# A change to a kernel

A Trainium2 kernel in Tile for eight cores. Each change is traced through the code before it is run; then its result is given, and at the end why.

## The inputs

From the reference program:

~~~python
kernel_name = 'mk_xattn_ffn_d1_seqx_r4_284fc3'
~~~

The reference program's inputs, by name, type and shape, before any split over the cores:

~~~text
x: bfloat16 [8, 256, 256]
ctx_1024: bfloat16 [8, 120, 256]
L0_xattn_ln_m_g: bfloat16 [256]
L0_xattn_ln_m_b: bfloat16 [256]
L0_xattn_ln_l_g: bfloat16 [256]
L0_xattn_ln_l_b: bfloat16 [256]
L0_xattn_Wq: bfloat16 [256, 1024]
L0_xattn_Wkv: bfloat16 [256, 2048]
L0_xattn_Wout: bfloat16 [1024, 256]
L0_ffn_gate_w: bfloat16 [256, 8]
L0_ffn_w1: bfloat16 [8, 256, 1024]
L0_ffn_w3: bfloat16 [8, 256, 1024]
L0_ffn_w2: bfloat16 [8, 1024, 256]
~~~

## The kernel

This version passes the check below.

~~~python
from contextlib import ExitStack
from concourse import bass, mybir
from concourse.dve_ops import TENSOR_MUL_SAT
BF = mybir.dt.bfloat16
F32 = mybir.dt.float32
I32 = mybir.dt.int32
ALU = mybir.AluOpType
ACT = mybir.ActivationFunctionType
AX = mybir.AxisListType
EPS = 1e-5
E, CAP = 8, 256
FMAX = 3.4028234e38
SAFE_NORM2 = 320.0
def input_shard_spec():
    return {
        "x": (("core_a", "core_b", "hbm"), None, None),
        "ctx_1024": (("core_a", "core_b", "hbm"), None, None),
    }
def flat(ap):
    return ap.rearrange("p a b -> p (a b)")
def kernel(tc, ins, outs):
    nc = tc.nc
    ET = mybir.EngineType
    x, ctx = ins["x"], ins["ctx_1024"]
    wq, wkv, wo = ins["L0_xattn_Wq"], ins["L0_xattn_Wkv"], ins["L0_xattn_Wout"]
    gw, w1, w3, w2 = (ins["L0_ffn_" + n] for n in ("gate_w", "w1", "w3", "w2"))
    out = outs[0]
    with ExitStack() as st:
        cp = st.enter_context(tc.sbuf_pool(name="const", bufs=1))
        wp = st.enter_context(tc.sbuf_pool(name="work", bufs=2))
        sp = st.enter_context(tc.sbuf_pool(name="small", bufs=4))
        x_sb = cp.tile([128, 2, 256], BF, name="x_sb")
        ctx_sb = cp.tile([128, 256], BF, name="ctx_sb")
        gb = cp.tile([128, 4, 2], BF, name="gb")
        wq_sb = cp.tile([128, 2, 1024], BF, name="wq_sb")
        wkv_sb = cp.tile([128, 2, 2048], BF, name="wkv_sb")
        wo_sb = cp.tile([128, 8, 256], BF, name="wo_sb")
        gw_sb = cp.tile([128, 2, 8], BF, name="gw_sb")
        W1 = cp.tile([128, E, 2, 1024], BF, name="W1")
        W3 = cp.tile([128, E, 2, 1024], BF, name="W3")
        W2 = cp.tile([128, E, 8, 256], BF, name="W2")
        def ld(eng, o, i):
            eng.dma_start(out=o, in_=i)
        def vec(n):
            return ins["L0_xattn_" + n].rearrange("(p c) -> p c", c=2)
        def wcols(w, a, b):
            return w[:, a:b].rearrange("(p c) f -> p c f", c=2)
        ld(nc.sync, x_sb[:], x[0].rearrange("(p c) d -> p c d", c=2))
        ld(nc.scalar, ctx_sb[:120, :], ctx[0])
        ld(nc.sync, gb[:, 0, :], vec("ln_l_g"))
        ld(nc.scalar, gb[:, 2, :], vec("ln_m_g"))
        ld(nc.sync, gb[:, 1, :], vec("ln_l_b"))
        ld(nc.scalar, gb[:, 3, :], vec("ln_m_b"))
        for f in (0, 512):
            ld(nc.sync, wkv_sb[:, :, f : f + 512], wcols(wkv, f, f + 512))
            ld(nc.scalar, wq_sb[:, :, f : f + 512], wcols(wq, f, f + 512))
        for f in (1024, 1536):
            ld(nc.sync, wkv_sb[:, :, f : f + 512], wcols(wkv, f, f + 512))
        ld(nc.sync, gw_sb[:], gw.rearrange("(p c) e -> p c e", c=2))
        ld(nc.sync, wo_sb[:], wo.rearrange("(j p) d -> p j d", p=128))
        for e in range(E):
            ld(nc.sync, W1[:, e], w1[e].rearrange("(p c) f -> p c f", c=2))
            ld(nc.sync, W3[:, e], w3[e].rearrange("(p c) f -> p c f", c=2))
            ld(nc.sync, W2[:, e], w2[e].rearrange("(j p) d -> p j d", p=128))
        ones = cp.tile([128, 128], BF, name="ones")
        zeros = cp.tile([128, 512], BF, name="zeros")
        mhalf = cp.tile([128, 2], F32, name="mhalf")
        ident = cp.tile([128, 128], BF, name="ident")
        upper = cp.tile([128, 128], BF, name="upper")
        iota1 = cp.tile([128, CAP], BF, name="iota1")
        hsel = cp.tile([128, 2, 2], BF, name="hsel")
        nc.vector.memset(zeros[:], 0.0)
        nc.vector.memset(ones[:], 1.0)
        nc.vector.memset(mhalf[:], -0.5)
        nc.vector.memset(hsel[:], 0.0)
        nc.vector.memset(hsel[0:64, 0, 0:1], 64.0)
        nc.vector.memset(hsel[64:128, 0, 1:2], 64.0)
        nc.vector.memset(hsel[0:64, 1, 0:1], 1.0)
        nc.vector.memset(hsel[64:128, 1, 1:2], 1.0)
        nc.gpsimd.affine_select(out=ident[:], in_=ones[:], pattern=[[-1, 128]], compare_op=ALU.is_equal, fill=0.0, base=0, channel_multiplier=1)
        dum = cp.tile([1, 1], F32, name="dum")
        nc.vector.memset(dum[:], 0.0)
        nc.scalar.activation(dum[:], dum[:], ACT.Exp)
        kvT = cp.tile([128, 2, 376], BF, name="kvT")
        v_sb = cp.tile([128, 3, 16, 65], BF, name="v_sb")
        qT = cp.tile([128, 8, 256], BF, name="qT")
        kT = cp.tile([128, 8, 384], BF, name="kT")
        sq = cp.tile([128, 8, 640], BF, name="sq")
        x1 = cp.tile([128, 2, 256], F32, name="x1")
        def rsqrt(rs, mv, n, rows, a, b):
            nc.vector.tensor_scalar(rs[:rows, :n], mv[:rows, :n, 1], a, b, ALU.mult, ALU.add)
            nc.gpsimd.tensor_tensor(rs[:rows, :n], rs[:rows, :n], mhalf[:rows, :n], ALU.pow)
        def stats(mv_slice, src, rows):
            s6 = sp.tile([128, 6], F32, name="s6")
            nc.vector.bn_stats(s6[:rows], src)
            nc.vector.bn_aggr(mv_slice, s6[:rows])
        xh = cp.tile([128, 2, 256], BF, name="xh")
        ch = cp.tile([128, 256], BF, name="ch")
        mvx = sp.tile([128, 2, 2], F32, name="mvx")
        mvc = sp.tile([128, 1, 2], F32, name="mvc")
        rsx = sp.tile([128, 2], F32, name="rsx")
        rsc = sp.tile([128, 2], F32, name="rsc")
        for c in range(2):
            stats(mvx[:, c, :], x_sb[:, c, :], 128)
        rsqrt(rsx, mvx, 2, 128, 1.0 + EPS, EPS * EPS)
        stats(mvc[:120, 0, :], ctx_sb[:120, :], 120)
        rsqrt(rsc, mvc, 1, 120, 1.0, EPS)
        nc.gpsimd.memset(kT[:, :, 376:384], 0.0)
        nc.gpsimd.memset(v_sb[:, 0:2, :, 64:65], 1.0)
        nc.gpsimd.memset(v_sb[96:128, 2, :, :], 0.0)
        nc.gpsimd.memset(v_sb[0:96, 2, :, 64:65], 1.0)
        nc.gpsimd.memset(v_sb[96:120, 2, :, 64:65], 1.0)
        nc.gpsimd.affine_select(out=upper[:], in_=ones[:], pattern=[[1, 128]], compare_op=ALU.is_gt, fill=0.0, base=0, channel_multiplier=-1)
        nc.gpsimd.iota(iota1[:], pattern=[[1, CAP]], base=1, channel_multiplier=0, allow_small_or_imprecise_dtypes=True)
        for c in range(2):
            nc.vector.tensor_scalar(xh[:, c, :], x_sb[:, c, :], mvx[:, c, 0:1], rsx[:, c : c + 1], ALU.subtract, ALU.mult)
        nc.vector.tensor_scalar(ch[:120, :], ctx_sb[:120, :], mvc[:120, 0, 0:1], rsc[:120, 0:1], ALU.subtract, ALU.mult)
        flag = cp.tile([1, 1], I32, name="flag")
        gbf = cp.tile([128, 4, 2], F32, name="gbf")
        nc.vector.tensor_copy(gbf[:], gb[:])
        with tc.psum_pool(name="pS", bufs=2) as pS, tc.psum_pool(name="pJ", bufs=1) as pJ:
            acc = pJ.tile([128, 2, 256], F32, name="acc")
            for _ in range(14):
                nc.tensor.matmul(flat(acc[:]), zeros[:, :128], zeros[:], start=True, stop=False, skip_group_check=True)
            tps = []
            for dc in range(2):
                tp = pS.tile([128, 2, 1024], BF, name="S")
                tps.append(tp)
                for c in range(2):
                    nc.tensor.transpose(tp[:, 0, c * 128 : c * 128 + 128], xh[:, c, dc::2], ident[:])
            for dc in range(2):
                nc.tensor.transpose(tps[dc][:, 1, 0:120], ch[:120, dc::2], ident[:120, :120])
            nc.vector.tensor_scalar(kvT[:, 0, 0:256], tps[0][:, 0, 0:256], gbf[:, 0, 0:1], gbf[:, 1, 0:1], ALU.mult, ALU.add)
            nc.scalar.activation(kvT[:, 1, 0:256], tps[1][:, 0, 0:256], ACT.Identity, scale=gbf[:, 0, 1:2], bias=gbf[:, 1, 1:2])
            nc.vector.tensor_scalar(kvT[:, 0, 256:376], tps[0][:, 1, 0:120], gbf[:, 2, 0:1], gbf[:, 3, 0:1], ALU.mult, ALU.add)
            nc.scalar.activation(kvT[:, 1, 256:376], tps[1][:, 1, 0:120], ACT.Identity, scale=gbf[:, 2, 1:2], bias=gbf[:, 3, 1:2])
            pts, osb, aTs = {}, {}, {}
            def proj_q(hp):
                t = pJ.tile([128, 512], F32, name="J", bufs=2)
                for c in range(2):
                    nc.tensor.matmul(t[:, :256], wq_sb[:, c, hp * 128 : hp * 128 + 128], kvT[:, c, 0:256], start=c == 0, stop=c == 1)
                nc.scalar.activation(qT[:, hp, :], t[:, :256], ACT.Copy, scale=0.125)
                nc.gpsimd.tensor_tensor(sq[:, hp, 0:256], qT[:, hp, :], qT[:, hp, :], ALU.mult)
            def proj_k(hp):
                t = pJ.tile([128, 512], F32, name="J", bufs=2)
                for c in range(2):
                    nc.tensor.matmul(t[:, :376], wkv_sb[:, c, hp * 128 : hp * 128 + 128], kvT[:, c, :], start=c == 0, stop=c == 1)
                nc.vector.tensor_copy(kT[:, hp, 0:376], t[:, :376])
                nc.gpsimd.tensor_tensor(sq[:, hp, 256:640], kT[:, hp, :], kT[:, hp, :], ALU.mult)
            def vproj(hf, kc):
                n = 128 if kc < 2 else 120
                t = pJ.tile([128, 512], F32, name="J", bufs=2)
                for c in range(2):
                    nc.tensor.matmul(t[:n, :], kvT[:, c, kc * 128 : kc * 128 + n], wkv_sb[:, c, 1024 + hf * 512 : 1536 + hf * 512], start=c == 0, stop=c == 1)
                o, i = v_sb[:n, kc, 8 * hf : 8 * hf + 8, 0:64], t[:n].rearrange("p (h d) -> p h d", d=64)
                if kc == 1:
                    nc.scalar.activation(o, i, ACT.Copy)
                else:
                    nc.vector.tensor_copy(o, i)
            def scores_x(hp):
                pts[hp] = pt = wp.tile([128, 2, 3, 256], BF, name="pt", bufs=3)
                X = pS.tile([128, 2, 512], F32, name="S")
                for kc in range(2):
                    for h in range(2):
                        r = slice(64 * h, 64 * h + 64)
                        nc.tensor.matmul(X[:, h, kc * 256 : kc * 256 + 256], kT[r, hp, kc * 128 : kc * 128 + 128], qT[r, hp, :], start=True, stop=True)
                nc.scalar.activation(pt[:, :, 0:2, :].rearrange("p h k q -> p h (k q)"), X[:], ACT.Exp)
            def scores_y(hp):
                Y = pS.tile([128, 2, 512], F32, name="S")
                for h in range(2):
                    r = slice(64 * h, 64 * h + 64)
                    nc.tensor.matmul(Y[:, h, 0:256], kT[r, hp, 256:384], qT[r, hp, :], start=True, stop=True)
                nc.scalar.activation(pts[hp][:, :, 2, :], Y[:, :, 0:256], ACT.Exp)
            def av(hp):
                pt = pts[hp]
                O = pJ.tile([128, 2, 2, 65], F32, name="misc")
                for qc in range(2):
                    for h in range(2):
                        for kc in range(3):
                            nc.tensor.matmul(O[:, qc, h, :], pt[:, h, kc, qc * 128 : qc * 128 + 128], v_sb[:, kc, 2 * hp + h, :], start=kc == 0, stop=kc == 2)
                rd = sp.tile([128, 2, 2], F32, name="rd")
                nc.vector.reciprocal(rd[:], O[:, :, :, 64])
                osb[hp] = o_sb = wp.tile([128, 2, 2, 64], BF, name="o_sb")
                nc.vector.tensor_tensor(o_sb[:], O[:, :, :, 0:64], rd[:].unsqueeze(3).to_broadcast([128, 2, 2, 64]), ALU.mult)
            def turn(hp):
                at = pJ.tile([128, 2, 128], BF, name="misc")
                for qc in range(2):
                    nc.tensor.transpose(at[:, qc, :], osb[hp][:, qc].rearrange("p h d -> p (h d)"), ident[:])
                aTs[hp] = aT = wp.tile([128, 2, 128], BF, name="aT")
                nc.vector.tensor_copy(aT[:], at[:])
            def wout(hp):
                for qc in range(2):
                    nc.tensor.matmul(acc[:, qc, :], aTs[hp][:, qc, :], wo_sb[:, hp, :], start=False, stop=hp == 7, skip_group_check=True)
            def check():
                chk = pJ.tile([128, 8, 5, 2], F32, name="J", bufs=2)
                for hp in range(8):
                    for k in range(5):
                        nc.tensor.matmul(chk[:, hp, k, :], sq[:, hp, k * 128 : k * 128 + 128], hsel[:, 0 if k < 2 else 1, :], start=True, stop=True)
                cmx = sp.tile([128, 1], BF, name="cmx")
                nc.vector.tensor_reduce(cmx[:], chk[:].rearrange("p a b c -> p (a b c)"), AX.X, ALU.max)
                return cmx
            def check2(cmx):
                crow = pJ.tile([1, 128], F32, name="J", bufs=2)
                nc.tensor.matmul(crow[:], cmx[:], ident[:], start=True, stop=True)
                cm1 = sp.tile([1, 1], F32, name="cm1")
                nc.vector.tensor_reduce(cm1[:], crow[:], AX.X, ALU.max)
                nc.vector.tensor_scalar(flag[:], cm1[:], SAFE_NORM2, None, ALU.is_gt)
            with tc.manual_schedule(engines={ET.PE, ET.Activation, ET.DVE}):
                proj_k(0)
                proj_q(0)
                for i in range(8):
                    scores_x(i)
                    if i < 7:
                        proj_q(i + 1)
                    if i >= 2:
                        turn(i - 2)
                    if i < 7:
                        proj_k(i + 1)
                    scores_y(i)
                    if i >= 3:
                        wout(i - 3)
                    if i < 2:
                        for kc in range(3):
                            vproj(i, kc)
                    if i >= 1:
                        av(i - 1)
                turn(6)
                cmx = check()
                av(7)
                wout(5)
                check2(cmx)
                wout(6)
                turn(7)
                wout(7)
            for qc in range(2):
                nc.vector.tensor_tensor(x1[:, qc, :], acc[:, qc, :], x_sb[:, qc, :], ALU.add)
        fl = nc.values_load(flag[0:1, 0:1], engines=(ET.PE, ET.Activation, ET.DVE), min_val=0, max_val=1) if hasattr(nc, "values_load") else None
        with tc.If(fl != 0, preferred_fallthrough_block=False):
            with tc.psum_pool(name="fS", bufs=2) as fS, tc.psum_pool(name="fJ", bufs=1) as fJ:
                acc = fJ.tile([128, 2, 256], F32, name="acc")
                nc.tensor.matmul(flat(acc[:]), zeros[:, :128], zeros[:], start=True, stop=False, skip_group_check=True)
                Pm = wp.tile([128, 2, 384], BF, name="Pm")
                nc.vector.memset(Pm[:], 0.0)
                for hp in range(8):
                    o_sb = wp.tile([128, 2, 2, 64], BF, name="o_sb")
                    for qc in range(2):
                        S = fS.tile([128, 2, 512], F32, name="S")
                        for h in range(2):
                            r = slice(64 * h, 64 * h + 64)
                            nc.tensor.matmul(S[:, h, :376], qT[r, hp, qc * 128 : qc * 128 + 128], kT[r, hp, :376], start=True, stop=True)
                        nm = sp.tile([128, 2], F32, name="nm")
                        nc.vector.tensor_reduce(nm[:], S[:, :, :376], AX.X, ALU.max, negate=True)
                        for h in range(2):
                            nc.scalar.activation(Pm[:, h, :376], S[:, h, :376], ACT.Exp, bias=nm[:, h : h + 1])
                        ptp = fJ.tile([128, 2, 3, 128], BF, name="ptp")
                        for h in range(2):
                            for kc in range(3):
                                nc.tensor.transpose(ptp[:, h, kc, :], Pm[:, h, kc * 128 : kc * 128 + 128], ident[:])
                        pT = wp.tile([128, 2, 3, 128], BF, name="pT")
                        nc.vector.tensor_copy(pT[:], ptp[:])
                        O = fJ.tile([128, 2, 65], F32, name="misc")
                        for h in range(2):
                            for kc in range(3):
                                nc.tensor.matmul(O[:, h, :], pT[:, h, kc, :], v_sb[:, kc, 2 * hp + h, :], start=kc == 0, stop=kc == 2)
                        rd = sp.tile([128, 2], F32, name="rdf")
                        nc.vector.reciprocal(rd[:], O[:, :, 64])
                        nc.vector.tensor_tensor(o_sb[:, qc], O[:, :, 0:64], rd[:].unsqueeze(2).to_broadcast([128, 2, 64]), ALU.mult)
                    at = fJ.tile([128, 2, 128], BF, name="misc")
                    for qc in range(2):
                        nc.tensor.transpose(at[:, qc, :], o_sb[:, qc].rearrange("p h d -> p (h d)"), ident[:])
                    aT = wp.tile([128, 2, 128], BF, name="aT")
                    nc.vector.tensor_copy(aT[:], at[:])
                    for qc in range(2):
                        nc.tensor.matmul(acc[:, qc, :], aT[:, qc, :], wo_sb[:, hp, :], start=False, stop=hp == 7, skip_group_check=True)
                for qc in range(2):
                    nc.vector.tensor_tensor(x1[:, qc, :], acc[:, qc, :], x_sb[:, qc, :], ALU.add)
        h = cp.tile([128, 2, 256], BF, name="h")
        hT = cp.tile([128, 2, 256], BF, name="hT")
        mask = cp.tile([128, 2, 8], BF, name="mask")
        lsum = cp.tile([128, 2], F32, name="lsum")
        gate = cp.tile([128, 2, 8], F32, name="gate")
        gateb = cp.tile([128, 2, 8], BF, name="gateb")
        pm = cp.tile([128, 2, 8], F32, name="pm")
        cnt = cp.tile([1, 8], I32, name="cnt")
        oneh = cp.tile([128, 2, E, CAP], BF, name="oneh")
        gs = cp.tile([128, E, 2], F32, name="gs")
        xT = cp.tile([128, E, 2, CAP], BF, name="xT")
        hTb = [cp.tile([128, 8, CAP], BF, name=f"hTb{i}") for i in range(2)]
        for t in hTb:
            nc.gpsimd.memset(t[:], 0.0)
        mvh = sp.tile([128, 2, 2], F32, name="mvh")
        rsh = sp.tile([128, 2], F32, name="rsh")
        for qc in range(2):
            stats(mvh[:, qc, :], x1[:, qc, :], 128)
        rsqrt(rsh, mvh, 2, 128, 1.0, EPS)
        for qc in range(2):
            nc.vector.tensor_scalar(h[:, qc, :], x1[:, qc, :], mvh[:, qc, 0:1], rsh[:, qc : qc + 1], ALU.subtract, ALU.mult)
        nc.scalar.activation(dum[:], dum[:], ACT.Silu)
        res = cp.tile([128, 2, 256], BF, name="res")
        with tc.psum_pool(name="pH", bufs=2, reuse_waits="tile") as pH, tc.psum_pool(name="p1", bufs=1, reuse_waits="tile") as p1:
            tp = pH.tile([128, 2, 256], BF, name="h1")
            for qc in range(2):
                for dc in range(2):
                    nc.tensor.transpose(tp[:, dc, qc * 128 : qc * 128 + 128], h[:, qc, dc::2], ident[:])
            nc.vector.tensor_copy(hT[:, 0, :], tp[:, 0, :])
            nc.scalar.activation(hT[:, 1, :], tp[:, 1, :], ACT.Copy)
            lg = pH.tile([128, 2, 8], F32, name="h3")
            for qc in range(2):
                for dc in range(2):
                    nc.tensor.matmul(lg[:, qc, :], hT[:, dc, qc * 128 : qc * 128 + 128], gw_sb[:, dc, :], start=dc == 0, stop=dc == 1)
            for qc in range(2):
                m8 = sp.tile([128, 8], F32, name="m8")
                nc.vector.max(m8[:], lg[:, qc, :])
                nc.vector.tensor_scalar(mask[:, qc, :], lg[:, qc, :], m8[:, 1:2], None, ALU.is_ge)
                nc.vector.tensor_scalar(lsum[:, qc : qc + 1], m8[:, 0:1], m8[:, 1:2], -0.5, ALU.add, ALU.mult)
                nc.scalar.activation(gate[:, qc, :], lg[:, qc, :], ACT.Tanh, bias=lsum[:, qc : qc + 1])
            pos = pH.tile([128, 2, 8], F32, name="h1")
            cn = pH.tile([1, 8], F32, name="h3")
            nc.tensor.matmul(cn[:], ones[:, 0:1], mask[:, 0, :], start=True, stop=False)
            nc.tensor.matmul(cn[:], ones[:, 0:1], mask[:, 1, :], start=False, stop=True)
            nc.tensor.matmul(pos[:, 0, :], upper[:], mask[:, 0, :], start=True, stop=True)
            nc.tensor.matmul(pos[:, 1, :], ones[:], mask[:, 0, :], start=True, stop=False)
            nc.tensor.matmul(pos[:, 1, :], upper[:], mask[:, 1, :], start=False, stop=True)
            nc.vector.tensor_scalar(cnt[:], cn[:], 1.0, None, ALU.max)
            nc.vector.scalar_tensor_tensor(pm[:], pos[:], 1.0, mask[:], ALU.add, ALU.mult)
            for e in range(E):
                for qc in range(2):
                    nc.vector.tensor_scalar(oneh[:, qc, e, :], iota1[:], pm[:, qc, e : e + 1], None, ALU.is_equal)
            nc.vector.tensor_scalar(gateb[:], gate[:], 0.5, 0.5, ALU.mult, ALU.add)
            oacc = p1.tile([128, 2, 256], F32, name="oacc")
            nc.tensor.matmul(flat(oacc[:]), zeros[:, :128], zeros[:], start=True, stop=False, skip_group_check=True)
            ych = p1.tile([128, 2, 256], F32, name="y")
            sP, sPB, sA, sAP, sAB, sV, sVP = {}, {}, {}, {}, {}, {}, {}
            def shapes(e):
                src = cnt[0:1, e : e + 1]
                n = nc.tensor.value_load(src, min_val=1, max_val=256)
                b = ((n + 127) // 256) * 255 + 1
                sP[e], sPB[e] = nc.tensor.shape_register(2 * e), nc.tensor.shape_register(2 * e + 1)
                nc.tensor.move_shape([sP[e], sPB[e]], [[(1, n)], [(1, b)]])
                n = nc.scalar.value_load(src, min_val=1, max_val=256)
                b = ((n + 127) // 256) * 255 + 1
                sA[e], sAP[e], sAB[e] = (nc.scalar.shape_register(3 * e + i) for i in range(3))
                nc.scalar.move_shape([sA[e], sAP[e], sAB[e]], [[(1, n), (CAP, 2)], [(1, n), (n, 2)], [(1, b)]])
                n = nc.vector.value_load(src, min_val=1, max_val=256)
                sV[e], sVP[e] = nc.vector.shape_register(2 * e), nc.vector.shape_register(2 * e + 1)
                nc.vector.move_shape([sV[e], sVP[e]], [[(1, n), (CAP, 2)], [(1, n * 2)]])
            def gather(e):
                xg = p1.tile([128, 2, CAP], F32, name="xg")
                for dc in range(2):
                    for qc in range(2):
                        nc.tensor.matmul(xg[:, dc, :].shape_from_register(sP[e]), h[:, qc, dc::2], oneh[:, qc, e, :].shape_from_register(sP[e]), start=qc == 0, stop=qc == 1)
                nc.scalar.activation(xT[:, e].shape_from_register(sA[e]), xg[:].shape_from_register(sA[e]), ACT.Copy)
            def layer1(e, hb):
                for jj in range(4):
                    h1 = pH.tile([128, 2, CAP], F32, name="h1")
                    h3 = pH.tile([128, 2, CAP], F32, name="h3")
                    for w, t in ((W1, h1), (W3, h3)):
                        for j in range(2):
                            f0 = (2 * jj + j) * 128
                            for c in range(2):
                                nc.tensor.matmul(t[:, j, :].shape_from_register(sP[e]), w[:, e, c, f0 : f0 + 128], xT[:, e, c, :].shape_from_register(sP[e]), start=c == 0, stop=c == 1)
                    ab = wp.tile([128, 2 * CAP], BF, name="ab")
                    nc.scalar.activation(ab[:].rearrange("p (a b) -> p a b", a=2).shape_from_register(sAP[e]), h1[:].shape_from_register(sA[e]), ACT.Silu)
                    nc.vector.custom_op(TENSOR_MUL_SAT, out=hb[:, 2 * jj : 2 * jj + 2, :].shape_from_register(sV[e]), in0=h3[:].shape_from_register(sV[e]), in1=ab[:].shape_from_register(sVP[e]), s0=FMAX, s1=-FMAX)
            def slotmap(e):
                ct = p1.tile([128, 2, 2, 128], BF, name="ct")
                for blk in range(2):
                    for qc in range(2):
                        nc.tensor.transpose(ct[:, blk, qc, :], oneh[:, qc, e, blk * 128 : blk * 128 + 128], ident[:])
                C = wp.tile([128, 2, 2, 128], BF, name="C")
                nc.vector.tensor_copy(C[:], ct[:])
                return C
            def layer2(e, hb):
                for j in range(8):
                    nc.tensor.matmul(ych[:, 0, :], hb[:, j, 0:128], W2[:, e, j, :], start=j == 0, stop=j == 7)
                for j in range(8):
                    nc.tensor.matmul(ych[:, 1, :].shape_from_register(sPB[e]), hb[:, j, 128:256], W2[:, e, j, :].shape_from_register(sPB[e]), start=j == 0, stop=j == 7)
                y = wp.tile([128, 2, 256], BF, name="yb")
                nc.scalar.activation(y[:, 0, :], ych[:, 0, :], ACT.Copy, scale=gs[:, e, 0:1])
                nc.scalar.activation(y[:, 1, :].shape_from_register(sAB[e]), ych[:, 1, :].shape_from_register(sAB[e]), ACT.Copy, scale=gs[:, e, 1:2])
                return y
            def combine(e, y, C):
                for qc in range(2):
                    nc.tensor.matmul(oacc[:, qc, :], C[:, 0, qc, :], y[:, 0, :], start=False, stop=False, skip_group_check=True)
                    nc.tensor.matmul(oacc[:, qc, :].shape_from_register(sPB[e]), C[:, 1, qc, :], y[:, 1, :].shape_from_register(sPB[e]), start=False, stop=e == E - 1 and qc == 1, skip_group_check=True)
            for e in range(E):
                shapes(e)
                gather(e)
            gps = p1.tile([128, E, 2], F32, name="xg")
            for e in range(E):
                for blk in range(2):
                    for qc in range(2):
                        nc.tensor.matmul(gps[:, e, blk : blk + 1], oneh[:, qc, e, blk * 128 : blk * 128 + 128], gateb[:, qc, e : e + 1], start=qc == 0, stop=qc == 1)
            nc.vector.tensor_copy(gs[:], gps[:])
            Y, C = {}, {}
            for i in range(E + 2):
                if i < E:
                    layer1(i, hTb[i % 2])
                    C[i] = slotmap(i)
                if 1 <= i < E + 1:
                    Y[i - 1] = layer2(i - 1, hTb[(i - 1) % 2])
                if i >= 2:
                    combine(i - 2, Y[i - 2], C[i - 2])
            for qc in range(2):
                nc.vector.tensor_tensor(res[:, qc, :], oacc[:, qc, :], x1[:, qc, :], ALU.add)
        every = cp.tile([128, 8, 512], BF, name="every")
        with tc.collective(replica_groups=[list(range(8))], shared_outs=[every[:]], sems=1) as cc:
            (recv,) = cc.sems
            inc = cc.remote_dma_broadcast_einops(every[:], flat(res[:]), remote_sem=recv, repeat="R p f -> S p R f")
            cc.wait_inc(recv, inc, acquire=[every[:]])
        nc.sync.dma_start(out=out.rearrange("r (p c) d -> p r (c d)", c=2), in_=every[:])
~~~

## The check

Each version is built for the chip and then run in the instruction-level simulator with its race detector on. The run must end, and the outputs must be finite and agree with the reference within bounds. A version can fail by a data race, a semaphore race, a deadlock, NaN or inf, wrong values, a read of memory that it has not written, or a refusal by the build. The simulator fills memory that was never written with NaN and refuses most reads of bytes that still belong to an earlier tile. Tile gives a tile its slot at its first write; tiles of one tag take their slots in the order in which the code first writes them, while other ready work may be reordered; a deadlock over slots is found when the kernel is built.

## Change 1, to the kernel above

~~~diff
--- before.py
+++ after.py
@@ -51,11 +51,12 @@
         ld(nc.scalar, gb[:, 2, :], vec("ln_m_g"))
         ld(nc.sync, gb[:, 1, :], vec("ln_l_b"))
         ld(nc.scalar, gb[:, 3, :], vec("ln_m_b"))
-        for f in (0, 512):
-            ld(nc.sync, wkv_sb[:, :, f : f + 512], wcols(wkv, f, f + 512))
-            ld(nc.scalar, wq_sb[:, :, f : f + 512], wcols(wq, f, f + 512))
+        ld(nc.sync, wkv_sb[:, :, 0:512], wcols(wkv, 0, 512))
+        ld(nc.scalar, wq_sb[:, :, 0:512], wcols(wq, 0, 512))
         for f in (1024, 1536):
             ld(nc.sync, wkv_sb[:, :, f : f + 512], wcols(wkv, f, f + 512))
+        ld(nc.sync, wkv_sb[:, :, 512:1024], wcols(wkv, 512, 1024))
+        ld(nc.sync, wq_sb[:, :, 512:1024], wcols(wq, 512, 1024))
         ld(nc.sync, gw_sb[:], gw.rearrange("(p c) e -> p c e", c=2))
         ld(nc.sync, wo_sb[:], wo.rearrange("(j p) d -> p j d", p=128))
         for e in range(E):
@@ -139,7 +140,10 @@
                 t = pJ.tile([128, 512], F32, name="J", bufs=2)
                 for c in range(2):
                     nc.tensor.matmul(t[:, :256], wq_sb[:, c, hp * 128 : hp * 128 + 128], kvT[:, c, 0:256], start=c == 0, stop=c == 1)
-                nc.scalar.activation(qT[:, hp, :], t[:, :256], ACT.Copy, scale=0.125)
+                if hp == 0:
+                    nc.scalar.activation(qT[:, hp, :], t[:, :256], ACT.Copy, scale=0.125)
+                else:
+                    nc.vector.tensor_scalar(qT[:, hp, :], t[:, :256], 0.125, None, ALU.mult)
                 nc.gpsimd.tensor_tensor(sq[:, hp, 0:256], qT[:, hp, :], qT[:, hp, :], ALU.mult)
             def proj_k(hp):
                 t = pJ.tile([128, 512], F32, name="J", bufs=2)
@@ -183,7 +187,7 @@
                 osb[hp] = o_sb = wp.tile([128, 2, 2, 64], BF, name="o_sb")
                 nc.vector.tensor_tensor(o_sb[:], O[:, :, :, 0:64], rd[:].unsqueeze(3).to_broadcast([128, 2, 2, 64]), ALU.mult)
             def turn(hp):
-                at = pJ.tile([128, 2, 128], BF, name="misc")
+                at = pJ.tile([128, 2, 128], BF, name="J", bufs=2)
                 for qc in range(2):
                     nc.tensor.transpose(at[:, qc, :], osb[hp][:, qc].rearrange("p h d -> p (h d)"), ident[:])
                 aTs[hp] = aT = wp.tile([128, 2, 128], BF, name="aT")
@@ -210,13 +214,13 @@
                 proj_q(0)
                 for i in range(8):
                     scores_x(i)
+                    scores_y(i)
                     if i < 7:
                         proj_q(i + 1)
                     if i >= 2:
                         turn(i - 2)
                     if i < 7:
                         proj_k(i + 1)
-                    scores_y(i)
                     if i >= 3:
                         wout(i - 3)
                     if i < 2:
@@ -224,6 +228,7 @@
                             vproj(i, kc)
                     if i >= 1:
                         av(i - 1)
+                nc.scalar.activation(dum[:], dum[:], ACT.Silu)
                 turn(6)
                 cmx = check()
                 av(7)
@@ -234,7 +239,7 @@
                 wout(7)
             for qc in range(2):
                 nc.vector.tensor_tensor(x1[:, qc, :], acc[:, qc, :], x_sb[:, qc, :], ALU.add)
-        fl = nc.values_load(flag[0:1, 0:1], engines=(ET.PE, ET.Activation, ET.DVE), min_val=0, max_val=1) if hasattr(nc, "values_load") else None
+        fl = nc.values_load(flag[0:1, 0:1], engines=(ET.PE, ET.Activation, ET.DVE), min_val=0, max_val=1)
         with tc.If(fl != 0, preferred_fallthrough_block=False):
             with tc.psum_pool(name="fS", bufs=2) as fS, tc.psum_pool(name="fJ", bufs=1) as fJ:
                 acc = fJ.tile([128, 2, 256], F32, name="acc")
@@ -279,128 +284,165 @@
         mask = cp.tile([128, 2, 8], BF, name="mask")
         lsum = cp.tile([128, 2], F32, name="lsum")
         gate = cp.tile([128, 2, 8], F32, name="gate")
-        gateb = cp.tile([128, 2, 8], BF, name="gateb")
         pm = cp.tile([128, 2, 8], F32, name="pm")
-        cnt = cp.tile([1, 8], I32, name="cnt")
-        oneh = cp.tile([128, 2, E, CAP], BF, name="oneh")
-        gs = cp.tile([128, E, 2], F32, name="gs")
+        cnt = cp.tile([1, 9], I32, name="cnt")
+        oneh = cp.tile([128, E, 2, CAP], BF, name="oneh")
+        dg = cp.tile([128, E, 2, 128], BF, name="dg")
         xT = cp.tile([128, E, 2, CAP], BF, name="xT")
         hTb = [cp.tile([128, 8, CAP], BF, name=f"hTb{i}") for i in range(2)]
-        for t in hTb:
+        yTs = [cp.tile([128, 2, CAP], BF, name=f"yTs{i}") for i in range(2)]
+        Cs = [cp.tile([128, 2, 2, 128], BF, name=f"C{i}") for i in range(2)]
+        ys = [cp.tile([128, 2, 256], BF, name=f"ys{i}") for i in range(2)]
+        res = cp.tile([128, 2, 256], BF, name="res")
+        for t in yTs + Cs:
             nc.gpsimd.memset(t[:], 0.0)
         mvh = sp.tile([128, 2, 2], F32, name="mvh")
         rsh = sp.tile([128, 2], F32, name="rsh")
-        for qc in range(2):
-            stats(mvh[:, qc, :], x1[:, qc, :], 128)
-        rsqrt(rsh, mvh, 2, 128, 1.0, EPS)
-        for qc in range(2):
-            nc.vector.tensor_scalar(h[:, qc, :], x1[:, qc, :], mvh[:, qc, 0:1], rsh[:, qc : qc + 1], ALU.subtract, ALU.mult)
-        nc.scalar.activation(dum[:], dum[:], ACT.Silu)
-        res = cp.tile([128, 2, 256], BF, name="res")
-        with tc.psum_pool(name="pH", bufs=2, reuse_waits="tile") as pH, tc.psum_pool(name="p1", bufs=1, reuse_waits="tile") as p1:
+        CLAMPED = "the counts are clamped to 1..256 when they are written"
+        def count(eng, e):
+            return nc.values_load(cnt[0:1, e : e + 1], engines=[eng], min_val=1, max_val=CAP, skip_runtime_bounds_check_because=CLAMPED)
+        P, A, V = nc.tensor.shape_register, nc.scalar.shape_register, nc.vector.shape_register
+        def shape_pe(e):
+            nc.tensor.move_shape([P(e)], [[(1, count(ET.PE, e))]])
+        def shape_act(e):
+            n = count(ET.Activation, e)
+            nc.scalar.move_shape([A(2 * e), A(2 * e + 1)], [[(1, n), (CAP, 2)], [(1, n), (n, 2)]])
+        def shape_dve(e):
+            n = count(ET.DVE, e)
+            nc.vector.move_shape([V(2 * e), V(2 * e + 1)], [[(1, n), (CAP, 2)], [(1, n * 2)]])
+        def onehot(e):
+            for qc in range(2):
+                nc.vector.tensor_scalar(oneh[:, e, qc, :], iota1[:], pm[:, qc, e : e + 1], None, ALU.is_equal)
+        def gdiag(e):
+            for qc in range(2):
+                nc.vector.tensor_scalar(dg[:, e, qc, :], ident[:], gate[:, qc, e : e + 1], None, ALU.mult)
+        with (
+            tc.psum_pool(name="pH", bufs=2, reuse_waits="tile") as pH,
+            tc.psum_pool(name="p1", bufs=1, reuse_waits="tile") as p1,
+            tc.manual_schedule(engines={ET.PE, ET.Activation, ET.DVE}),
+        ):
+            for qc in range(2):
+                stats(mvh[:, qc, :], x1[:, qc, :], 128)
+            rsqrt(rsh, mvh, 2, 128, 1.0, EPS)
+            oacc = p1.tile([128, 2, 256], F32, name="oacc")
+            for _ in range(8):
+                nc.tensor.matmul(flat(oacc[:]), zeros[:, :128], zeros[:], start=True, stop=False, skip_group_check=True)
             tp = pH.tile([128, 2, 256], BF, name="h1")
-            for qc in range(2):
+            tq = pH.tile([128, 2, 256], BF, name="h1")
+            lg = pH.tile([128, 2, 8], F32, name="h3")
+            for qc, t in enumerate((tp, tq)):
+                nc.vector.tensor_scalar(h[:, qc, :], x1[:, qc, :], mvh[:, qc, 0:1], rsh[:, qc : qc + 1], ALU.subtract, ALU.mult)
                 for dc in range(2):
-                    nc.tensor.transpose(tp[:, dc, qc * 128 : qc * 128 + 128], h[:, qc, dc::2], ident[:])
-            nc.vector.tensor_copy(hT[:, 0, :], tp[:, 0, :])
-            nc.scalar.activation(hT[:, 1, :], tp[:, 1, :], ACT.Copy)
-            lg = pH.tile([128, 2, 8], F32, name="h3")
+                    nc.tensor.transpose(t[:, dc, 0:128], h[:, qc, dc::2], ident[:])
+                if qc == 0:
+                    nc.scalar.activation(hT[:, :, 0:128], t[:, :, 0:128], ACT.Copy)
+                else:
+                    nc.vector.tensor_copy(hT[:, :, 128:256], t[:, :, 0:128])
             for qc in range(2):
                 for dc in range(2):
                     nc.tensor.matmul(lg[:, qc, :], hT[:, dc, qc * 128 : qc * 128 + 128], gw_sb[:, dc, :], start=dc == 0, stop=dc == 1)
-            for qc in range(2):
-                m8 = sp.tile([128, 8], F32, name="m8")
-                nc.vector.max(m8[:], lg[:, qc, :])
-                nc.vector.tensor_scalar(mask[:, qc, :], lg[:, qc, :], m8[:, 1:2], None, ALU.is_ge)
-                nc.vector.tensor_scalar(lsum[:, qc : qc + 1], m8[:, 0:1], m8[:, 1:2], -0.5, ALU.add, ALU.mult)
-                nc.scalar.activation(gate[:, qc, :], lg[:, qc, :], ACT.Tanh, bias=lsum[:, qc : qc + 1])
+            m8 = [sp.tile([128, 8], F32, name=f"m8{qc}") for qc in range(2)]
+            for qc in range(2):
+                nc.vector.max(m8[qc][:], lg[:, qc, :])
+                nc.vector.tensor_scalar(mask[:, qc, :], lg[:, qc, :], m8[qc][:, 1:2], None, ALU.is_ge)
+            cn = pH.tile([1, 8], F32, name="h3")
             pos = pH.tile([128, 2, 8], F32, name="h1")
-            cn = pH.tile([1, 8], F32, name="h3")
             nc.tensor.matmul(cn[:], ones[:, 0:1], mask[:, 0, :], start=True, stop=False)
             nc.tensor.matmul(cn[:], ones[:, 0:1], mask[:, 1, :], start=False, stop=True)
             nc.tensor.matmul(pos[:, 0, :], upper[:], mask[:, 0, :], start=True, stop=True)
             nc.tensor.matmul(pos[:, 1, :], ones[:], mask[:, 0, :], start=True, stop=False)
             nc.tensor.matmul(pos[:, 1, :], upper[:], mask[:, 1, :], start=False, stop=True)
-            nc.vector.tensor_scalar(cnt[:], cn[:], 1.0, None, ALU.max)
+            nc.vector.tensor_scalar(cnt[:, 0:8], cn[:], 1.0, 256.0, ALU.max, ALU.min)
             nc.vector.scalar_tensor_tensor(pm[:], pos[:], 1.0, mask[:], ALU.add, ALU.mult)
-            for e in range(E):
-                for qc in range(2):
-                    nc.vector.tensor_scalar(oneh[:, qc, e, :], iota1[:], pm[:, qc, e : e + 1], None, ALU.is_equal)
-            nc.vector.tensor_scalar(gateb[:], gate[:], 0.5, 0.5, ALU.mult, ALU.add)
-            oacc = p1.tile([128, 2, 256], F32, name="oacc")
-            nc.tensor.matmul(flat(oacc[:]), zeros[:, :128], zeros[:], start=True, stop=False, skip_group_check=True)
-            ych = p1.tile([128, 2, 256], F32, name="y")
-            sP, sPB, sA, sAP, sAB, sV, sVP = {}, {}, {}, {}, {}, {}, {}
-            def shapes(e):
-                src = cnt[0:1, e : e + 1]
-                n = nc.tensor.value_load(src, min_val=1, max_val=256)
-                b = ((n + 127) // 256) * 255 + 1
-                sP[e], sPB[e] = nc.tensor.shape_register(2 * e), nc.tensor.shape_register(2 * e + 1)
-                nc.tensor.move_shape([sP[e], sPB[e]], [[(1, n)], [(1, b)]])
-                n = nc.scalar.value_load(src, min_val=1, max_val=256)
-                b = ((n + 127) // 256) * 255 + 1
-                sA[e], sAP[e], sAB[e] = (nc.scalar.shape_register(3 * e + i) for i in range(3))
-                nc.scalar.move_shape([sA[e], sAP[e], sAB[e]], [[(1, n), (CAP, 2)], [(1, n), (n, 2)], [(1, b)]])
-                n = nc.vector.value_load(src, min_val=1, max_val=256)
-                sV[e], sVP[e] = nc.vector.shape_register(2 * e), nc.vector.shape_register(2 * e + 1)
-                nc.vector.move_shape([sV[e], sVP[e]], [[(1, n), (CAP, 2)], [(1, n * 2)]])
+            onehot(0)
+            for qc in range(2):
+                nc.vector.tensor_scalar(lsum[:, qc : qc + 1], m8[qc][:, 0:1], m8[qc][:, 1:2], -0.5, ALU.add, ALU.mult)
+                nc.scalar.activation(gate[:, qc, :], lg[:, qc, :], ACT.Tanh, bias=lsum[:, qc : qc + 1])
+            nc.vector.tensor_reduce(cnt[:, 8:9], cnt[:, 0:8], AX.X, ALU.max)
+            onehot(1)
+            nc.vector.tensor_scalar(gate[:], gate[:], 0.5, 0.5, ALU.mult, ALU.add)
             def gather(e):
                 xg = p1.tile([128, 2, CAP], F32, name="xg")
                 for dc in range(2):
                     for qc in range(2):
-                        nc.tensor.matmul(xg[:, dc, :].shape_from_register(sP[e]), h[:, qc, dc::2], oneh[:, qc, e, :].shape_from_register(sP[e]), start=qc == 0, stop=qc == 1)
-                nc.scalar.activation(xT[:, e].shape_from_register(sA[e]), xg[:].shape_from_register(sA[e]), ACT.Copy)
-            def layer1(e, hb):
-                for jj in range(4):
-                    h1 = pH.tile([128, 2, CAP], F32, name="h1")
-                    h3 = pH.tile([128, 2, CAP], F32, name="h3")
-                    for w, t in ((W1, h1), (W3, h3)):
-                        for j in range(2):
-                            f0 = (2 * jj + j) * 128
-                            for c in range(2):
-                                nc.tensor.matmul(t[:, j, :].shape_from_register(sP[e]), w[:, e, c, f0 : f0 + 128], xT[:, e, c, :].shape_from_register(sP[e]), start=c == 0, stop=c == 1)
-                    ab = wp.tile([128, 2 * CAP], BF, name="ab")
-                    nc.scalar.activation(ab[:].rearrange("p (a b) -> p a b", a=2).shape_from_register(sAP[e]), h1[:].shape_from_register(sA[e]), ACT.Silu)
-                    nc.vector.custom_op(TENSOR_MUL_SAT, out=hb[:, 2 * jj : 2 * jj + 2, :].shape_from_register(sV[e]), in0=h3[:].shape_from_register(sV[e]), in1=ab[:].shape_from_register(sVP[e]), s0=FMAX, s1=-FMAX)
-            def slotmap(e):
-                ct = p1.tile([128, 2, 2, 128], BF, name="ct")
+                        nc.tensor.matmul(xg[:, dc, :].shape_from_register(P(e)), h[:, qc, dc::2], oneh[:, e, qc, :].shape_from_register(P(e)), start=qc == 0, stop=qc == 1)
+                nc.scalar.activation(xT[:, e].shape_from_register(A(2 * e)), xg[:].shape_from_register(A(2 * e)), ACT.Copy)
+            def layer1(e, jj):
+                hb = hTb[e % 2]
+                h1 = pH.tile([128, 2, CAP], F32, name="h1")
+                h3 = pH.tile([128, 2, CAP], F32, name="h3")
+                for w, t in ((W1, h1), (W3, h3)):
+                    for j in range(2):
+                        f0 = (2 * jj + j) * 128
+                        for c in range(2):
+                            nc.tensor.matmul(t[:, j, :].shape_from_register(P(e)), w[:, e, c, f0 : f0 + 128], xT[:, e, c, :].shape_from_register(P(e)), start=c == 0, stop=c == 1)
+                ab = wp.tile([128, 2 * CAP], BF, name="ab", bufs=3)
+                nc.scalar.activation(ab[:].rearrange("p (a b) -> p a b", a=2).shape_from_register(A(2 * e + 1)), h1[:].shape_from_register(A(2 * e)), ACT.Silu)
+                nc.vector.custom_op(TENSOR_MUL_SAT, out=hb[:, 2 * jj : 2 * jj + 2, :].shape_from_register(V(2 * e)), in0=h3[:].shape_from_register(V(2 * e)), in1=ab[:].shape_from_register(V(2 * e + 1)), s0=FMAX, s1=-FMAX)
+            yps = {}
+            def layer2(e, dc):
+                if dc == 0:
+                    yps[e] = p1.tile([128, 2, CAP], F32, name="yT")
+                for j in range(8):
+                    nc.tensor.matmul(yps[e][:, dc, :].shape_from_register(P(e)), W2[:, e, j, dc * 128 : dc * 128 + 128], hTb[e % 2][:, j, :].shape_from_register(P(e)), start=j == 0, stop=j == 7)
+                if dc == 1:
+                    nc.scalar.activation(yTs[e % 2][:].shape_from_register(A(2 * e)), yps[e][:].shape_from_register(A(2 * e)), ACT.Copy)
+            def slots(e):
+                cy = p1.tile([128, 4, 256], BF, name="cy")
+                i = e % 2
                 for blk in range(2):
                     for qc in range(2):
-                        nc.tensor.transpose(ct[:, blk, qc, :], oneh[:, qc, e, blk * 128 : blk * 128 + 128], ident[:])
-                C = wp.tile([128, 2, 2, 128], BF, name="C")
-                nc.vector.tensor_copy(C[:], ct[:])
-                return C
-            def layer2(e, hb):
-                for j in range(8):
-                    nc.tensor.matmul(ych[:, 0, :], hb[:, j, 0:128], W2[:, e, j, :], start=j == 0, stop=j == 7)
-                for j in range(8):
-                    nc.tensor.matmul(ych[:, 1, :].shape_from_register(sPB[e]), hb[:, j, 128:256], W2[:, e, j, :].shape_from_register(sPB[e]), start=j == 0, stop=j == 7)
-                y = wp.tile([128, 2, 256], BF, name="yb")
-                nc.scalar.activation(y[:, 0, :], ych[:, 0, :], ACT.Copy, scale=gs[:, e, 0:1])
-                nc.scalar.activation(y[:, 1, :].shape_from_register(sAB[e]), ych[:, 1, :].shape_from_register(sAB[e]), ACT.Copy, scale=gs[:, e, 1:2])
-                return y
-            def combine(e, y, C):
+                        o, r = cy[:, blk, qc * 128 : qc * 128 + 128], dg[:, e, qc, :]
+                        if blk:
+                            o, r = o.shape_from_register(P(9)), r.shape_from_register(P(9))
+                        nc.tensor.matmul(o, oneh[:, e, qc, blk * 128 : blk * 128 + 128], r, start=True, stop=True)
+                for blk in range(2):
+                    for dc in range(2):
+                        o, r = cy[:, 2 + blk, dc * 128 : dc * 128 + 128], ident[:]
+                        if blk:
+                            o, r = o.shape_from_register(P(9)), r.shape_from_register(P(9))
+                        nc.tensor.matmul(o, yTs[i][:, dc, blk * 128 : blk * 128 + 128], r, is_transpose=True)
+                nc.vector.tensor_copy(Cs[i][:, 0], cy[:, 0, :].rearrange("p (q t) -> p q t", q=2))
+                nc.vector.tensor_copy(ys[i][:, 0, :], cy[:, 2, :])
+                nc.vector.tensor_copy(Cs[i][:, 1].rearrange("p q t -> p (q t)").shape_from_register(V(17)), cy[:, 1, :].shape_from_register(V(17)))
+                nc.vector.tensor_copy(ys[i][:, 1, :].shape_from_register(V(17)), cy[:, 3, :].shape_from_register(V(17)))
+            def combine(e):
+                i = e % 2
                 for qc in range(2):
-                    nc.tensor.matmul(oacc[:, qc, :], C[:, 0, qc, :], y[:, 0, :], start=False, stop=False, skip_group_check=True)
-                    nc.tensor.matmul(oacc[:, qc, :].shape_from_register(sPB[e]), C[:, 1, qc, :], y[:, 1, :].shape_from_register(sPB[e]), start=False, stop=e == E - 1 and qc == 1, skip_group_check=True)
-            for e in range(E):
-                shapes(e)
-                gather(e)
-            gps = p1.tile([128, E, 2], F32, name="xg")
-            for e in range(E):
-                for blk in range(2):
-                    for qc in range(2):
-                        nc.tensor.matmul(gps[:, e, blk : blk + 1], oneh[:, qc, e, blk * 128 : blk * 128 + 128], gateb[:, qc, e : e + 1], start=qc == 0, stop=qc == 1)
-            nc.vector.tensor_copy(gs[:], gps[:])
-            Y, C = {}, {}
+                    nc.tensor.matmul(oacc[:, qc, :], Cs[i][:, 0, qc, :], ys[i][:, 0, :], start=False, stop=False, skip_group_check=True)
+                    nc.tensor.matmul(oacc[:, qc, :].shape_from_register(P(8)), Cs[i][:, 1, qc, :], ys[i][:, 1, :].shape_from_register(P(8)), start=False, stop=e == E - 1 and qc == 1, skip_group_check=True)
+            shape_pe(0)
+            shape_act(0)
+            shape_dve(0)
+            gather(0)
+            gdiag(0)
+            shape_pe(1)
+            shape_act(1)
+            n = count(ET.PE, 8)
+            nc.tensor.move_shape([P(8), P(9)], [[(1, ((n + 127) // 256) * 255 + 1)], [(1, ((n + 127) // 256) * 127 + 1)]])
+            n = count(ET.DVE, 8)
+            nc.vector.move_shape([V(17)], [[(1, ((n + 127) // 256) * 255 + 1)]])
             for i in range(E + 2):
-                if i < E:
-                    layer1(i, hTb[i % 2])
-                    C[i] = slotmap(i)
-                if 1 <= i < E + 1:
-                    Y[i - 1] = layer2(i - 1, hTb[(i - 1) % 2])
-                if i >= 2:
-                    combine(i - 2, Y[i - 2], C[i - 2])
+                for jj in range(4):
+                    if i < E:
+                        layer1(i, jj)
+                    if jj == 0 and i < E - 1:
+                        shape_dve(i + 1)
+                    if jj == 1 and i >= 2:
+                        slots(i - 2)
+                    if jj == 2 and i < E - 1:
+                        gather(i + 1)
+                    if jj >= 2 and 1 <= i <= E:
+                        layer2(i - 1, jj - 2)
+                    if jj == 3:
+                        if i < E - 2:
+                            onehot(i + 2)
+                            shape_pe(i + 2)
+                            shape_act(i + 2)
+                        if i < E - 1:
+                            gdiag(i + 1)
+                        if i >= 2:
+                            combine(i - 2)
             for qc in range(2):
                 nc.vector.tensor_tensor(res[:, qc, :], oacc[:, qc, :], x1[:, qc, :], ALU.add)
         every = cp.tile([128, 8, 512], BF, name="every")
~~~

### Trace

1. Hunks in diff order.
 - Loads: `wkv_sb` and `wq_sb` columns 512:1024 now load after the V columns, all on sync.
 - `proj_q`: for hp>0 the scale to `qT` moves from ACT to DVE.
 - `turn`: `at` moves from tag "misc" to "J" (2 slots).
 - Loop: `scores_y(i)` now follows `scores_x(i)`; the Silu warm-up moves up to behind the loop, before `turn(6)`; the `hasattr` guard goes.
 - FFN tiles: `gateb` and `gs` go; `cnt` is [1,9]; `oneh` becomes [E,2,CAP]; `dg`, `yTs`, `Cs`, `ys` are new; the `hTb` memset becomes memsets of `yTs` and `Cs`.
 - FFN body: manual schedule for PE, ACT and DVE; transposed `layer2` into "yT"; `slots` into the new bank "cy"; `combine` reads `Cs` and `ys`.

2. Loads. Every byte of `wkv_sb` and `wq_sb` is still written: 0:512, 1024:2048, 512:1024 and 0:512, 512:1024. Only the arrival order changes, and the readers are Tile-tracked.

3. Attention order. Does `scores_y(i)` read anything not yet made? It reads `kT[r, hp, 256:384]` and `qT`, made by `proj_k(i)` and `proj_q(i)` in the previous trip; columns 376:384 come from the gpsimd memset. For i=0 both precede the loop. `pts[i]` is set in `scores_x(i)`. `tensor_scalar(qT..., t[:, :256], 0.125, None, ALU.mult)` has one PSUM input and an SBUF output, legal for VectorE.

4. Tag "J". For i=2 the first writes are proj_q(3), turn(0), proj_k(3). Each tile's last reader is issued before the function returns, so two slots suffice. `aT`: turn(1) at i=3 precedes wout(0), so two live tiles meet two slots; turn(2) at i=4 comes after wout(0). `o_sb`: turn(i-2) precedes av(i-1). At the tail, turn(6), av(7), wout(5), wout(6), turn(7) needs the aT slot of hp 5, released by wout(5). No cycle appears.

5. FFN PSUM. "h1" 2 slots × 2048 B and "h3" 2 × 2048 B take four banks. `oacc`, "xg" and "yT" take one each, and `cy` is 4·256·2 = 2048 B, one bank. The total is 8 of 8. The attention and fallback pools are closed by then.

6. Router. `tp` and `tq` fill the two "h1" slots, `pos` reuses `tp` after the ACT copy; `lg` and `cn` fill "h3". The later Tanh reads `lg`; no further "h3" slot is requested until layer1(0,0), after those Tanh lines. `gate` becomes 0.5·tanh+0.5 before `gdiag(0)`. `cnt[:, 0:8]` is clamped to 1..256 and column 8 is its max, written before `count(ET.PE, 8)`.

7. Shapes at first use. i=0: shape_pe, shape_act and shape_dve(0) precede gather(0); shape_pe and shape_act(1) precede gather(1) at jj=2; `shape_dve(1)` runs at jj=0, before layer1(1,0). A middle trip, i=3: gather(4) needs shape_pe(4), set at i=2 by `shape_pe(i + 2)`, and onehot(4) likewise. Last: i=5 sets expert 7, and gather(7) runs at i=6. PE indices are 0..9, ACT 0..15, DVE 0..15 and 17.

8. Does dropping the `hTb` memset expose unwritten bytes? `layer2` reads `hTb[e % 2][:, j, :].shape_from_register(P(e))`, just the n columns the custom op wrote for the same e, for j=0..7. That suspicion closes. `yTs` is read over all 128 columns per block, but is memset to zero, and later leftovers are finite values met by zero rows of C.

9. Second block. With max n=70, P(8)=1, P(9)=1, V(17)=1. `cy[:, 1, 0:1]` and `cy[:, 3, 0:1]` are written and then read. `combine` reads all of `Cs[i][:, 1]`, memset to zero, and column 0 of `ys`, just written. With max n≥129 the counts are 256, 128 and 256, so everything read was written.

10. Values of `slots`. `oneh.T @ diag(gate)` gives gate at [slot, token]; the transposed `yTs` gives [slot, d] with d = dc·128+p, matching `oacc` and `x1`. The arithmetic is right.

11. Are the operands of `slots` legal? `cy = p1.tile([128, 4, 256], BF, name="cy")` is a bf16 tile in PSUM. Its first four writes are `nc.tensor.matmul(o, oneh[:, e, qc, blk * 128 : blk * 128 + 128], r, start=True, stop=True)`, without `is_transpose`. The Trainium skill's PSUM page says TensorE on trn2 writes fp32 into PSUM, with transposes the sole exception, since they pass the input dtype through uncast; bf16 from an ordinary matmul is outside that.

12. Does the earlier kernel have the same form? Its bf16 PSUM tiles `tp`, `at`, `ct` and `ptp` are written only by `nc.tensor.transpose`; every real matmul targets F32: `acc`, `t`, `X`, `Y`, `O`, `chk`, `crow`, `S`, `lg`, `pos`, `cn`, `oacc`, `xg`, `ych`, `gps`. The C product is new in being a multiply with a gate diagonal into bf16. The other four writes to `cy` carry `is_transpose=True` and fall under the exception; these four do not. No line casts or views `o` as F32: `cy[:, blk, ...]` is passed as it is, for blk 0 and blk 1 and every expert. It is met while the instruction is built, independent of schedule or data.

13. Remaining places. `yT` is allocated at jj=2 and drained at jj=3 of the same trip, before the next trip asks for it. `yTs` parity: slots(i-2) and layer2(i-1) use different buffers. `ab` has three slots. `skip_runtime_bounds_check_because` and `values_load` on a list of engines are builder names whose definitions are left out; nothing is concluded from them.

14. Weighing. Dependencies, slots, shapes and values trace cleanly. The bf16 output of the ordinary matmuls into `cy` breaks a stated trn2 output-dtype rule on every schedule and precedes any run. The forecast is a refusal at build; the doubt is whether the builder enforces that rule, since the sums have one nonzero term and would otherwise come out right.

Verdict before the run: the build refuses it (chance of passing: 35 in 100).

### Result

The version was refused by the build.

~~~text
AssertionError: matmul output must be fp32 out.dtype=bfloat16
~~~

## Trying a fix

Steps 11 and 12 found this fault: `out.dtype=bfloat16` is the tile `cy`, written in `slots` by four ordinary matmuls with the `dg` diagonal. The repair gates `oneh` in place after its gather, so those four become transposes through `ident`, like the other four.

~~~diff
--- before.py
+++ after.py
@@ -287,6 +287,5 @@
         pm = cp.tile([128, 2, 8], F32, name="pm")
         cnt = cp.tile([1, 9], I32, name="cnt")
-        oneh = cp.tile([128, E, 2, CAP], BF, name="oneh")
-        dg = cp.tile([128, E, 2, 128], BF, name="dg")
+        oneh = cp.tile([128, 4, 2, CAP], BF, name="oneh")
         xT = cp.tile([128, E, 2, CAP], BF, name="xT")
         hTb = [cp.tile([128, 8, CAP], BF, name=f"hTb{i}") for i in range(2)]
@@ -313,8 +312,8 @@
         def onehot(e):
             for qc in range(2):
-                nc.vector.tensor_scalar(oneh[:, e, qc, :], iota1[:], pm[:, qc, e : e + 1], None, ALU.is_equal)
+                nc.vector.tensor_scalar(oneh[:, e % 4, qc, :], iota1[:], pm[:, qc, e : e + 1], None, ALU.is_equal)
         def gdiag(e):
             for qc in range(2):
-                nc.vector.tensor_scalar(dg[:, e, qc, :], ident[:], gate[:, qc, e : e + 1], None, ALU.mult)
+                nc.vector.tensor_scalar(oneh[:, e % 4, qc, :], oneh[:, e % 4, qc, :], gate[:, qc, e : e + 1], None, ALU.mult)
         with (
             tc.psum_pool(name="pH", bufs=2, reuse_waits="tile") as pH,
@@ -366,5 +365,5 @@
                 for dc in range(2):
                     for qc in range(2):
-                        nc.tensor.matmul(xg[:, dc, :].shape_from_register(P(e)), h[:, qc, dc::2], oneh[:, e, qc, :].shape_from_register(P(e)), start=qc == 0, stop=qc == 1)
+                        nc.tensor.matmul(xg[:, dc, :].shape_from_register(P(e)), h[:, qc, dc::2], oneh[:, e % 4, qc, :].shape_from_register(P(e)), start=qc == 0, stop=qc == 1)
                 nc.scalar.activation(xT[:, e].shape_from_register(A(2 * e)), xg[:].shape_from_register(A(2 * e)), ACT.Copy)
             def layer1(e, jj):
@@ -393,8 +392,8 @@
                 for blk in range(2):
                     for qc in range(2):
-                        o, r = cy[:, blk, qc * 128 : qc * 128 + 128], dg[:, e, qc, :]
+                        o, r = cy[:, blk, qc * 128 : qc * 128 + 128], ident[:]
                         if blk:
                             o, r = o.shape_from_register(P(9)), r.shape_from_register(P(9))
-                        nc.tensor.matmul(o, oneh[:, e, qc, blk * 128 : blk * 128 + 128], r, start=True, stop=True)
+                        nc.tensor.matmul(o, oneh[:, e % 4, qc, blk * 128 : blk * 128 + 128], r, is_transpose=True)
                 for blk in range(2):
                     for dc in range(2):
~~~

All eight writes to `cy` become bf16 transposes, and PSUM stays at eight banks. `gather(e)` precedes `gdiag(e)`, so it still reads ungated ones. Four `oneh` slots suffice: `slots(i - 2)` precedes `onehot(i + 2)`. That and the removed `dg` save 8 KiB per partition, since the change's constants bring SBUF near the usable 208 KiB. The remaining risk is a hidden refusal of register-shaped transposes or another new form. Chance of passing: 66 in 100.

The patched version passed the check.

The pass confirms that transposes through `ident` cure the fault for the check, and that in-place gating gives values within bounds; the patched version was not run on a chip. `dg` is given up, and `gdiag(e)` now waits for `gather(e)` to read `oneh`. The four-slot `oneh`, which makes `onehot(i + 2)` wait for `slots(i - 2)`, goes beyond the dtype fault. Counted from the tile shapes, the SBUF tiles of change 1 take about 214 KiB per partition, which is above the usable 208 KiB and not just near it. Without `dg` they take about 210 KiB, and with the four-slot `oneh` as well about 206 KiB. So its space was probably needed, but no run tested this. No other place needs mending.

## Why change 1 failed

The deciding rule is an output-dtype rule, which the builder asserts and the Trainium skill's PSUM page states too: on trn2 a TensorE matmul writes fp32 to PSUM, except for transposes, which write the input dtype uncast. Before the change, `slotmap` filled its bf16 tile `ct` only with `nc.tensor.transpose`, and the gate was applied separately, as the scale `gs` on the F32 output `ych`.

On a chip. The build refuses this version, so no program exists and nothing reaches a chip.

The trace in hindsight. The forecast was right. Step 11 decided it by asking the output dtype of the new matmul into `cy`, and step 12 separated the passing kernel's bf16 tiles, all written by transposes, from its F32 matmul targets. The trace counted PSUM banks in step 5 but never SBUF, so step 14's finding that slots trace cleanly does not cover SBUF space. Step 13 left the `values_load` keywords open; the patched version still calls `count`, which uses them, so they are accepted. The result settles step 14's doubt over whether the builder enforces the dtype rule. The refused version never ran, but the patched version keeps most of what steps 2 to 10 cleared and passes; the product with the gate diagonal in step 10 is gone from it.

To carry over. When a change folds a scale into what was a PE transpose, check whether the instruction is still a transpose: on trn2 an ordinary matmul must write an fp32 PSUM tile, and only transposes may write bf16.
